# A change to a kernel

A Trainium2 kernel in raw Bass. Each change is traced through the code before it is run; then its result is given, and at the end why.

## The inputs

From the reference program:

~~~python
kernel_name = 'mk_decoder_postln_d1_seqx_r4_5dc5e0'
~~~

The reference program's inputs, by name, type and shape:

~~~text
x: float32 [4, 512, 256]
ctx_512: float32 [4, 512, 128]
L0_attn_emb_weight: float32 [32, 16]
L0_attn_qkv_w: float32 [3072, 256]
L0_attn_o_w: float32 [256, 1024]
L0_xattn_Wk: float32 [256, 256]
L0_xattn_bk: float32 [256]
L0_xattn_Wq: float32 [256, 256]
L0_xattn_bq: float32 [256]
L0_xattn_Wv: float32 [256, 256]
L0_xattn_bv: float32 [256]
L0_xattn_Wck: float32 [128, 256]
L0_xattn_bck: float32 [256]
L0_xattn_Wcq: float32 [256, 256]
L0_xattn_bcq: float32 [256]
L0_xattn_Wcv: float32 [128, 256]
L0_xattn_bcv: float32 [256]
L0_xattn_Wp: float32 [256, 256]
L0_xattn_bp: float32 [256]
L0_ffn_W1: float32 [256, 64]
L0_ffn_b1: float32 [64]
L0_ffn_W2: float32 [64, 8]
L0_ffn_b2: float32 [8]
L0_ffn_Wa: float32 [8, 256, 1024]
L0_ffn_Wb: float32 [8, 1024, 256]
~~~

## The kernel

This version passes the check below. Parts that the changes do not touch are left out, as marked.

~~~python
from contextlib import ExitStack
import numpy as np
import concourse.bass as bass
from concourse import mybir
from concourse.alu_op_type import AluOpType as ALU
ACT = mybir.ActivationFunctionType
AX = mybir.AxisListType
F32, F16, I32 = mybir.dt.float32, mybir.dt.float16, mybir.dt.int32
P = 128
B, S, C, CC = 4, 512, 256, 128
NT = S // P
KC = C // P
H1, D1 = 16, 64
PAIRS = H1 // 2
H2, D2 = 16, 16
G2 = 4
GROUPS = H2 // G2
# ... lines 18 to 21 left out
LINE = 2 * S
E, FF, RH, TOPK = 8, 1024, 64, 3
FT = FF // P
# ... lines 25 to 31 left out
DMA = 16
class Linear:
    def __init__(self, turn, per=1, plus=0):
        self.turn, self.per, self.plus = turn, per, plus
# ... lines 36 to 42 left out
    def value(self):
        v = self.turn * self.per if self.per != 1 else self.turn
        return v + self.plus if self.plus > 0 else v - -self.plus if self.plus < 0 else v
def ds(start, size):
    return bass.ds(start.value() if isinstance(start, Linear) else start, size)
def wait(engine, semaphore, value):
    if isinstance(value, int) and value <= 0:
        return
    engine.wait_ge(semaphore, value.value() if isinstance(value, Linear) else value)
# ... lines 52 to 59 left out
def semaphores(nc, ctx, phase, names):
    return {n: ctx.enter_context(nc.semaphore(f"{phase}_{n}")) for n in names.split()}
# ... lines 62 to 97 left out
            def at(step, part):
                if step // steps == s:
                    due[step % steps].append(part)
# ... lines 101 to 113 left out
def normalise(nc, ctx, name, x_acc):
    n = B * NT
    sm = semaphores(nc, ctx, name, "stats aggr small root even odd")
    mv, st, rs = (ctx.enter_context(nc.sbuf_tensor(f"{name}_{k}", shape, F32))
                  for k, shape in (("mv", [P, n, 2]), ("st", [P, n, 6]), ("rs", [P, 4, n])))
    x = [x_acc[:, t * C:(t + 1) * C] for t in range(n)]
    for t in range(n):
        nc.vector.bn_stats(st[:, t, :], x[t]).then_inc(sm["stats"], 1)
    for t in range(n):
        wait(nc.vector, sm["stats"], t + 1)
        nc.vector.bn_aggr(mv[:, t, :], st[:, t, :]).then_inc(sm["aggr"], 1)
    wait(nc.vector, sm["aggr"], n)
    nc.vector.tensor_scalar(rs[:, 0, :], mv[:, :, 1], EPS, None, ALU.add).then_inc(sm["small"], 1)
# ... lines 127 to 134 left out
    for t in range(0, n, 2):
        nc.vector.tensor_scalar(x[t], x[t], mv[:, t, 0:1], rs[:, 2, t:t + 1], ALU.subtract, ALU.mult
                                ).then_inc(sm["even"], 1)
        o = t + 1
        nc.scalar.activation(x[o], x[o], ACT.Identity, bias=rs[:, 3, o:o + 1], scale=rs[:, 2, o:o + 1]
                             ).then_inc(sm["odd"], 1)
    def wait_for(engine, tiles):
# ... lines 142 to 150 stand in the diff
            n = KC * b + k
            bank = banks[n % len(banks)]
            wait(nc.tensor, sm["out"], n + 1 - len(banks))
            for t in range(NT):
                o = (b * NT + t) * C + k * P
# ... lines 156 to 161 stand in the diff
            nc.vector.tensor_tensor(lo[:, k, b * S:(b + 1) * S], bank[:, :], h, ALU.subtract).then_inc(sm["out"], 1)
    return sm["out"]
def load_input(nc, io, ld, x_acc, ident, emb, hot):
    nc.sync.dma_start(emb, io["emb"]).then_inc(ld["bias"], DMA)
    nc.sync.dma_start(hot, io["buckets"]).then_inc(ld["bias"], DMA)
    nc.sync.dma_start(ident[:, :], io["ident"]).then_inc(ld["x"], DMA)
    nc.sync.dma_start(x_acc[:, :].rearrange("p (t c) -> p t c", c=C),
                      io["x"].rearrange("b (t p) c -> p (b t) c", p=P)).then_inc(ld["x"], DMA)
def bias_lines(nc, ld, st, banks, emb, hot, l32, l16, lines32, lines16):
    wait(nc.tensor, ld["bias"], 2 * DMA)
    for i in range(4):
        nc.tensor.matmul(banks[i][0:H1, :], emb, hot[:, i * S:(i + 1) * S], start=True, stop=True).then_inc(st["pe"], 1)
    for i in range(4):
        wait(nc.scalar, st["pe"], i + 1)
        nc.scalar.activation((*l32, *l16)[i], banks[i][0:H1, :], ACT.Copy).then_inc(st["ev"], 1)
    wait(nc.sync, st["ev"], 4)
    for i in range(2):
        nc.sync.dma_start(lines32[:, i * S:(i + 1) * S], l32[i]).then_inc(st["st"], DMA)
        nc.sync.dma_start(lines16[:, i * S:(i + 1) * S], l16[i]).then_inc(st["st"], DMA)
def attention_1(nc, io, x_acc, xhi, xlo, ident, lines32, lines16, copies32, copies16):
    with ExitStack() as ctx:
        def sb(n, shape, dt=F32):
            return ctx.enter_context(nc.sbuf_tensor(f"a1_{n}", shape, dt))
        def bank(n):
            return ctx.enter_context(nc.psum_tensor(f"a1_{n}", [P, 512], F32))
        sm = semaphores(nc, ctx, "a1", "pe_a act_a dve_a dma_a pe_b dve_b pe_rows act_rows pe_s dve_s act_s pool_p "
                                 "pe_sum dve_r pe_o act_o pe_r dve_at pe_op dve_acc bias wl wsa wsb cst wo act_at pool_at first rest rbias0 rbias1")
        whi, wlo = sb("whi", [P, KC, 3 * H1 * D1], F16), sb("wlo", [P, KC, 3 * H1 * D1], F16)
        wohi, wolo = sb("wohi", [P, PAIRS, C], F16), sb("wolo", [P, PAIRS, C], F16)
        ones = sb("ones", [P, 1])
        carrier = sb("carrier", [1, 4])
        tile = sb("tile", [P, 2 * 2 * BAND])
        rtile = [sb(f"rtile{h}", [P, BAND], F16) for h in range(2)]
        nat = [sb(f"nat{p}", [P, 4, S], F16) for p in range(2)]
        q1 = [sb(f"q1{b}", [P, 2, S], F16) for b in range(B)]
        k1 = [sb(f"k1{b}", [P, 2, S], F16) for b in range(B)]
        q2 = [sb(f"q2{b}", [D1 + 2, 2, S], F16) for b in range(B)]
        k2 = [sb(f"k2{b}", [D1 + 2, 2, S], F16) for b in range(B)]
        v = [sb(f"v{b}", [P, NT, P]) for b in range(B)]
        junk = [sb(f"junk{p}", [P, S], F16) for p in range(2)]
# ... lines 202 to 212 left out
        ld, st = semaphores(nc, ctx, "a1_ld", "x bias"), semaphores(nc, ctx, "a1_st", "pe ev st")
        emb, hot = tile[0:BUCKETS, 0:H1], tile[0:BUCKETS, H1:H1 + 2 * LINE]
        l32, l16 = [ps[0][i][0:H1, :] for i in range(2)], [junk[i][0:H1, :] for i in range(2)]
        load_input(nc, io, ld, x_acc, ident, emb, hot)
        W3 = 3 * H1 * D1
        wst = [pt[p][h][:, :, :].rearrange("p a b -> p (a b)") for p in range(2) for h in range(2)]
        half = W3 // 2
        for k in range(KC):
            for j in range(2):
                nc.sync.dma_start(wst[2 * k + j][:, 0:half], io["qkv_wT"][k * P:(k + 1) * P, j * half:(j + 1) * half]
                                  ).then_inc(sm["wl"], DMA)
        bias_lines(nc, ld, st, bank_m + bank_s, emb, hot, l32, l16, lines32, lines16)
        wost = sbias_all[:, :]
        nc.sync.dma_start(wost.rearrange("p (h c) -> p h c", c=C), io["o_wT"].rearrange("(h p) c -> p h c", p=P)
                          ).then_inc(sm["wo"], DMA)
        for b in range(B):
            nc.sync.dma_start(k2[b][D1:D1 + 2, :, :], io["select1"]).then_inc(sm["cst"], DMA)
        nc.gpsimd.memset(ones[:, :], 1.0).then_inc(sm["cst"], 1)
        wait(nc.sync, st["st"], 4 * DMA)
        def copy_lines(engine, heads, done):
            for h in heads:
                for line, copies in ((lines16, copies16), (lines32, copies32)):
                    engine.dma_start(copies[h], bass.AP(line.tensor, h * LINE, [[0, P], [1, LINE]])).then_inc(done, DMA)
        copy_lines(nc.sync, range(2), sm["first"])
        wait(nc.gpsimd, st["st"], 4 * DMA)
        copy_lines(nc.gpsimd, range(2, H1), sm["rest"])
        transposed = transposed_halves(nc, ctx, "t1", bank_a, x_acc, ident, (xhi, xlo),
                                       lambda engine, n: wait(engine, ld["x"], 2 * DMA))
        wait(nc.scalar, sm["wl"], DMA * 4)
        for k in range(KC):
            for j in range(2):
                n = 2 * k + j
                w, h, l = wst[n][:, 0:half], whi[:, k, j * half:(j + 1) * half], wlo[:, k, j * half:(j + 1) * half]
                nc.scalar.activation(h, w, ACT.Copy, scale=WS).then_inc(sm["wsa"], 1)
                wait(nc.vector, sm["wsa"], n + 1)
                nc.vector.scalar_tensor_tensor(l, w, WS, h, ALU.mult, ALU.subtract).then_inc(sm["wsb"], 1)
        wait(nc.scalar, sm["wo"], DMA)
        h, l = (w[:, :, :].rearrange("p h c -> p (h c)") for w in (wohi, wolo))
        nc.scalar.activation(h, wost, ACT.Copy, scale=WS).then_inc(sm["wsa"], 1)
        wait(nc.vector, sm["wsa"], 5)
        nc.vector.scalar_tensor_tensor(l, wost, WS, h, ALU.mult, ALU.subtract).then_inc(sm["wsb"], 1)
        wait(nc.tensor, sm["wsb"], 5)
        wait(nc.tensor, transposed, KC * B)
        wait(nc.tensor, st["ev"], 4)
        wait(nc.tensor, sm["cst"], DMA * B + 1)
        wait(nc.scalar, sm["wsb"], 5)
        wait(nc.vector, sm["wsb"], 5)
        wait(nc.vector, st["st"], 4 * DMA)
        def half_of_ring(turn):
            return (turn.value() if isinstance(turn, Linear) else turn) % 2 * (2 * BAND)
        def load_bias(turn):
            wait(nc.sync, sm["dve_s"], 8 * B * turn - 8 * B)
            wait(nc.sync, sm["bias"], 2 * DMA * turn)
            copied(turn)
            for h in range(2):
                nc.sync.dma_start(tile[:, ds(half_of_ring(turn) + h * BAND, BAND)], band(copies32, turn, h)
                                  ).then_inc(sm["bias"], DMA)
        def load_rbias(turn, h):
            wait(nc.sync, sm["dve_b"], 8 * B * turn - (0 if h else NT))
            copied(turn)
            nc.sync.dma_start(rtile[h][:, :], band(copies16, turn, h)).then_inc((sm["rbias0"], sm["rbias1"])[h], DMA)
        def copied(turn):
            if isinstance(turn, int) and turn == 0:
                wait(nc.sync, sm["first"], 2 * 2 * DMA)
            else:
                wait(nc.sync, sm["rest"], 2 * (H1 - 2) * DMA)
        def band(copies, turn, h):
            start = (turn * 2 + h) * (P * LINE) + P - 1
            start = start.value() if isinstance(start, Linear) else start
            return bass.AP(copies.tensor, start, [[LINE - 1, P], [1, BAND]])
        def plan(u, b, turn, at):
            n, p = nat[b % 2], b % 2
            xs = slice(b * S, (b + 1) * S)
            later = not (isinstance(turn, int) and turn + 1 >= PAIRS)
            def proj_qk(part, k):
# ... lines 288 to 291 left out
                w = ds(turn * P + part * H1 * D1, P)
# ... lines 293 to 298 left out
            def evacuate(part):
# ... lines 300 to 303 left out
                nc.scalar.activation(n[:, 2 * part, :], bank_a[part][:, :], ACT.Copy).then_inc(sm["act_a"], 1)
# ... lines 305 to 311 left out
                for h in range(2):
                    hi, lo = n[h * D1:(h + 1) * D1, 2 * part, :], n[h * D1:(h + 1) * D1, 2 * part + 1, :]
# ... lines 314 to 317 left out
                    for dst, src in moves:
                        nc.sync.dma_start(dst, src).then_inc(sm["dma_a"], DMA)
# ... lines 320 to 330 left out
            def store_v():
                wait(nc.scalar, sm["pe_a"], 3 * u + 3)
                wait(nc.scalar, sm["pe_o"], u - B + 1)
# ... lines 334 to 344 left out
            def maximum(j):
# ... lines 346 to 352 left out
                if b == 0 and qb == 0:
                    wait(nc.vector, (sm["rbias0"], sm["rbias1"])[h], DMA * turn + DMA)
# ... lines 355 to 357 left out
                nc.vector.tensor_tensor_reduce(junk[j % 2][:, :], bank_m[j % 2][:, :], rtile[h][:, off:off + S], 1.0,
                                               -3e38, ALU.add, ALU.max, mx[b % 2][:, qb, h:h + 1]
                                               ).then_inc(sm["dve_b"], 1)
                if b == B - 1 and qb == NT - 1 and later:
                    load_rbias(turn + 1, h)
            for j in range(8):
                at(8 + j, lambda j=j: maximum(j))
            def rows():
                if b == 1 and later:
                    load_bias(turn + 1)
                wait(nc.tensor, sm["dve_b"], 8 * u + 8)
                left = 2 * u + 4
                wait(nc.tensor, sm["dve_a"], min(left, 2 * B * PAIRS) if isinstance(u, int) else left)
                for qb in range(NT):
                    mm = nc.tensor.transpose(bank_a[1][0:2, qb * P:(qb + 1) * P], mx[p][:, qb, :], ident[:, :])
                mm.then_inc(sm["pe_rows"], 1)
                wait(nc.scalar, sm["pe_rows"], u + 1)
                wait(nc.scalar, sm["dma_a"], 12 * DMA * u + 12 * DMA)
                for h in range(2):
                    nc.scalar.activation(q2[b][D1:D1 + 2, h, :], bank_a[1][0:2, :], ACT.Copy, scale=-1 / MAXROW
                                         ).then_inc(sm["act_rows"], 1)
            at(17, rows)
            def score(j):
# ... lines 381 to 391 left out
                if b == 0 and j == 0:
                    wait(nc.vector, sm["bias"], 2 * DMA * turn + 2 * DMA)
# ... lines 394 to 396 left out
            def exponential(j):
                kb, h = divmod(j, 2)
                if j == 0:
                    wait(nc.scalar, sm["pe_o"], u - 1)
# ... lines 401 to 404 left out
                if kb > 0:
                    c = 2 * (kb - 1) + h
                    if c == 0:
                        wait(nc.gpsimd, sm["pe_sum"], 2 * u - 2)
# ... lines 409 to 411 left out
                    nc.gpsimd.tensor_tensor(ps[p][h][:, :], pt[p][h][:, 0, :] if kb == 1 else ps[p][h][:, :],
                                            pt[p][h][:, kb, :], ALU.add).then_inc(sm["pool_p"], 1)
            def pv(kb):
                if kb == 0:
                    wait(nc.tensor, sm["act_o"], u)
# ... lines 417 to 420 left out
                if kb == NT - 1:
                    mm.then_inc(sm["pe_o"], 1)
# ... lines 423 to 427 left out
            def sums(h):
                wait(nc.tensor, sm["pool_p"], 6 * u + 5 + h)
                if h == 0:
                    wait(nc.tensor, sm["dve_acc"], 2 * u)
# ... lines 432 to 434 left out
                mm.then_inc(sm["pe_sum"], 1)
            def invert():
                wait(nc.vector, sm["pe_sum"], 2 * u + 2)
                nc.vector.reciprocal(r[p][:, :, :].rearrange("p a b -> p (a b)"), bank_p[:, 0:2 * NT]
                                     ).then_inc(sm["dve_r"], 1)
                wait(nc.scalar, sm["pe_o"], u + 1)
                wait(nc.scalar, sm["dve_at"], u)
                nc.scalar.activation(osb[:, :], bank_o[:, :], ACT.Copy).then_inc(sm["act_o"], 1)
            def spread():
                wait(nc.tensor, sm["dve_r"], u + 1)
# ... lines 445 to 449 left out
                mm.then_inc(sm["pe_r"], 1)
            def normalise():
                wait(nc.vector, sm["pe_r"], u + 1)
                wait(nc.vector, sm["act_o"], u + 1)
                nc.vector.tensor_tensor(a32[p][:, :], bank_p[:, :], osb[:, :], ALU.mult).then_inc(sm["dve_at"], 1)
            def split_a():
                wait(nc.scalar, sm["dve_at"], u + 1)
                wait(nc.scalar, sm["pe_op"], 2 * u - 2)
                nc.scalar.activation(a16[p][:, 0, :], a32[p][:, :], ACT.Copy).then_inc(sm["act_at"], 1)
                wait(nc.gpsimd, sm["act_at"], u + 1)
                nc.gpsimd.tensor_tensor(a16[p][:, 1, :], a32[p][:, :], a16[p][:, 0, :], ALU.subtract
                                        ).then_inc(sm["pool_at"], 1)
            def project_out(i):
                wait(nc.tensor, *((sm["pool_at"], u + 1) if i == 0 else (sm["dve_acc"], 2 * u + 1)))
# ... lines 464 to 469 left out
                mm.then_inc(sm["pe_op"], 1)
                wait(nc.vector, sm["pe_op"], 2 * u + i + 1)
                o = (b * NT + 2 * i) * C
                nc.vector.scalar_tensor_tensor(x_acc[:, o:o + 2 * C], bank_p[:, :], 1 / QS, x_acc[:, o:o + 2 * C],
                                               ALU.mult, ALU.add).then_inc(sm["dve_acc"], 1)
# ... lines 475 to 487 left out
def context_transposed(nc, ctx, banks, raw, loaded, ident, chi, clo):
    sm = semaphores(nc, ctx, "ctx", "pe hi lo")
    wait(nc.tensor, loaded, DMA)
    for b in range(B):
# ... lines 492 to 497 left out
        nc.scalar.activation(h, banks[b % 2][:, :], ACT.Copy).then_inc(sm["hi"], 1)
        wait(nc.vector, sm["hi"], b + 1)
        nc.vector.tensor_tensor(clo[:, b * S:(b + 1) * S], banks[b % 2][:, :], h, ALU.subtract).then_inc(sm["lo"], 1)
# ... lines 501 to 504 left out
def attention_2(nc, io, x_acc, xhi, xlo, chi, clo, ident, y, wp, vb, added):
    with ExitStack() as ctx:
        def sb(n, shape, dt=F32):
            return ctx.enter_context(nc.sbuf_tensor(f"a2_{n}", shape, dt))
        def bank(n):
            return ctx.enter_context(nc.psum_tensor(f"a2_{n}", [P, 512], F32))
        sm = semaphores(nc, ctx, "a2", "pe_a act_a act_v act_vall pe_vall dve_a dma_a dma_m pe_b dve_b pe_rows act_rows pe_s act_s pe_o act_o pe_t "
# ... lines 512 to 514 left out
        braw, bias = sb("braw", [P, 2, GROUPS]), sb("bias", [P, 2, GROUPS])
# ... lines 516 to 530 left out
        for i in range(2):
            nc.sync.dma_start(raw[i], io["w2"][:, i * (W2 // 2):(i + 1) * (W2 // 2)]).then_inc(sm["ld"], DMA)
        nc.sync.dma_start(braw[:, :, :], io["b2"]).then_inc(sm["ld"], DMA)
        for dst, name in ((tri_k, "tri_k"), (tri_q, "tri_q"), (identm, "identm")):
            nc.sync.dma_start(dst[:, :], io[name]).then_inc(sm["cst"], DMA)
        for b in range(B):
            nc.sync.dma_start(k[b][3 * PG:, :, :, :], io["select2"]).then_inc(sm["cst"], DMA)
# ... lines 538 to 541 left out
        nc.sync.dma_start(bp[:, :], bass.AP(io["bp"].tensor, 0, [[0, P], [1, C]])).then_inc(sm["ld_out"], DMA)
        ready = normalise(nc, ctx, "t2", x_acc)
        done_c = context_transposed(nc, ctx, bank_m, craw, sm["ld_ctx"], ident, chi, clo)
        wait(nc.scalar, sm["ld"], 3 * DMA)
        for i in range(2):
            part = slice(i * (W2 // 2), (i + 1) * (W2 // 2))
            nc.scalar.activation(whi[:, part], raw[i], ACT.Copy, scale=WS).then_inc(sm["wsa"], 1)
            wait(nc.vector, sm["wsa"], i + 1)
            nc.vector.scalar_tensor_tensor(wlo[:, part], raw[i], WS, whi[:, part], ALU.mult, ALU.subtract
                                           ).then_inc(sm["wsb"], 1)
        nc.vector.tensor_scalar(bias[:, :, :], braw[:, :, :], WS, None, ALU.mult).then_inc(sm["bias"], 1)
        done_x = transposed_halves(nc, ctx, "t2", bank_a + bank_s, x_acc, ident, (xhi, xlo), ready)
        wait(nc.gpsimd, sm["ld_out"], 3 * DMA)
        nc.gpsimd.tensor_tensor(vb[:, :], bvs[:, 0, :], bvs[:, 1, :], ALU.add).then_inc(sm["vb"], 1)
# ... lines 556 to 560 left out
        wait(nc.tensor, sm["wsb"], 2)
        wait(nc.tensor, done_c, B)
        wait(nc.tensor, done_x, KC * B)
        wait(nc.tensor, sm["cst"], (3 + B) * DMA)
        wait(nc.scalar, sm["wsb"], 2)
        wait(nc.scalar, sm["bias"], 1)
        wait(nc.vector, sm["bias"], 1)
        wait(nc.sync, sm["zero"], 2 * B)
        def product(out, parts, first=True, last=True):
# ... lines 570 to 573 left out
        for b in range(B):
            for i in range(NT):
# ... lines 576 to 587 left out
                nc.scalar.activation(vall[b][:, 2 * i:2 * i + 2, :].rearrange("p a c -> p (a c)"), bank_v[:, :],
                                     ACT.Copy, scale=1 / WS).then_inc(sm["act_vall"], 1)
# ... lines 590 to 593 left out
        def plan(u, b, turn, at):
# ... lines 595 to 605 left out
            def high(x):
                wait(nc.scalar, sm["pe_a"], 2 * u + 1 + x)
                if x == 0:
                    wait(nc.scalar, sm["dma_a"], MOVES * DMA * u - MOVES * DMA)
                    wait(nc.scalar, sm["dma_m"], MOVES_M * DMA * u - MOVES_M * DMA)
                nc.scalar.activation(n[:, x, :], bank_a[x][:, :], ACT.Identity, bias=bias[:, x, ds(turn, 1)]
                                     ).then_inc(sm["act_a"], 1)
            def low(x):
                wait(nc.vector, sm["act_a"], 2 * u + 1 + x)
                nc.vector.scalar_tensor_tensor(n[:, 2 + x, :], bank_a[x][:, :], bias[:, x, ds(turn, 1)], n[:, x, :],
                                               ALU.add, ALU.subtract).then_inc(sm["dve_a"], 1)
            def hand_on():
# ... lines 618 to 621 left out
                hi, lo = n[:, 0:2, :], n[:, 2:4, :]
                moves = []
                for i, (qhalf, khalf) in enumerate(((hi, hi), (lo, hi), (hi, lo))):
                    for pair in range(G2 // 2):
                        moves.append((q[b][i * PG:(i + 1) * PG, pair, :, :], qhalf[pair * PG:(pair + 1) * PG]))
# ... lines 627 to 629 left out
                for dst, src in moves[:MOVES_M]:
                    nc.sync.dma_start(dst, src).then_inc(sm["dma_m"], DMA)
                for dst, src in moves[MOVES_M:]:
                    nc.sync.dma_start(dst, src).then_inc(sm["dma_a"], DMA)
            def take_v():
                wait(nc.scalar, sm["pe_o"], 8 * u - 8 * B + 8)
                nc.scalar.activation(v[b][:, :, 0:D2].rearrange("p (a h) d -> p a h d", h=G2),
                                     vall[b][:, :, ds(turn * CG, CG)].rearrange("p a (h d) -> p a h d", h=G2),
                                     ACT.Copy).then_inc(sm["act_v"], 1)
            at(0, lambda: proj_qk(0, 0))
            at(4, lambda: proj_qk(0, 1))
            at(6, lambda: high(0))
            at(8, lambda: low(0))
            at(16, lambda: proj_qk(1, 0))
            at(20, lambda: proj_qk(1, 1))
            at(24, lambda: proj_qk(1, 2))
            at(26, lambda: high(1))
            at(28, lambda: low(1))
            at(28, hand_on)
            at(30, take_v)
            def maximum(j):
                x, qb, h = j // 16, j // G2 % NT, j % G2
# ... lines 652 to 665 left out
            def rows(x):
                wait(nc.tensor, sm["dve_b"], 32 * u + 16 * x + 16)
                if x == 0:
                    left = 2 * u + 4
                    wait(nc.tensor, sm["dve_a"], min(left, 2 * B * GROUPS) if isinstance(u, int) else left)
                wait(nc.tensor, sm["act_rows"], 2 * u + x)
                for qb in range(NT):
                    mm = nc.tensor.transpose(bank_a[1][0:G2, qb * P:(qb + 1) * P], mx[p][:, x * NT + qb, :],
                                             ident[:, :])
                mm.then_inc(sm["pe_rows"], 1)
                wait(nc.scalar, sm["pe_rows"], 2 * u + x + 1)
                if x == 0:
                    wait(nc.scalar, sm["dma_m"], MOVES_M * DMA * u + MOVES_M * DMA)
                nc.scalar.activation(q[b][3 * PG:, :, x, :], bank_a[1][0:G2, :].unsqueeze(1).to_broadcast([G2, 2, S]),
                                     ACT.Copy, scale=-1 / MAXROW).then_inc(sm["act_rows"], 1)
            def score(j):
                x, kb, h = j // 16, j // G2 % NT, j % G2
                first = kb * P if x == 0 else 0
# ... lines 684 to 694 left out
                if h == 0:
                    wait(nc.scalar, sm["pe_o"], 8 * u + j // G2 - 1)
# ... lines 697 to 699 left out
            def pv(g):
                x, kb = divmod(g, NT)
                first = kb * P if x == 0 else 0
# ... lines 703 to 707 left out
                for h in range(G2):
                    mm = nc.tensor.matmul(bank_o[x][h * 2 * D2:(h + 1) * 2 * D2, first:],
                                          v[b][:, (x * NT + kb) * G2 + h, :], pt[g % 2][:, h, first:],
                                          start=kb == 0, stop=kb == NT - 1)
                mm.then_inc(sm["pe_o"], 1)
            for j in range(32):
                at(43 + j, lambda j=j: maximum(j))
            for j in range(32):
                at(65 + j, lambda j=j: score(j))
            at(62, lambda: rows(0))
            at(76, lambda: rows(1))
            for g in range(8):
                at(70 + 4 * g, lambda g=g: pv(g))
            def out_of_bank(x):
                wait(nc.scalar, sm["pe_o"], 8 * u + 4 * x + 4)
                nc.scalar.activation(osb[x][:, :], bank_o[x][:, :], ACT.Copy).then_inc(sm["act_o"], 1)
            def turn_back(x):
                wait(nc.tensor, sm["act_o"], 2 * u + x + 1)
                for qb in range(NT):
                    mm = nc.tensor.transpose(bank_o[x][:, qb * P:(qb + 1) * P], osb[x][:, qb * P:(qb + 1) * P],
                                             ident[:, :])
                mm.then_inc(sm["pe_t"], 1)
            def weigh(x):
                turned = bank_o[x][:, :].rearrange("p (a d) -> p a d", d=2 * D2)
                wait(nc.vector, sm["pe_t"], 2 * u + x + 1)
                nc.vector.reciprocal(r[x][:, :], turned[:, :, D2]).then_inc(sm["dve_r"], 1)
                wait(nc.vector, sm["dve_r"], 2 * u + x + 1)
# ... lines 735 to 739 left out
            def add():
                wait(nc.vector, sm["dve_y"], 2 * u + 2)
                yt = [ys[x][:, :, :].rearrange("p (t h) d -> p t (h d)", t=NT) for x in range(2)]
                nc.vector.tensor_tensor(y[:, b * NT:(b + 1) * NT, ds(turn * CG, CG)], yt[0], yt[1], ALU.add
                                        ).then_inc(sm["dve_sum"], 1)
            at(84, lambda: out_of_bank(0))
            at(86, lambda: turn_back(0))
            at(88, lambda: weigh(0))
            at(100, lambda: out_of_bank(1))
            at(102, lambda: turn_back(1))
            at(104, lambda: weigh(1))
            at(106, add)
        schedule(nc, GROUPS * B, B, 32, (1, 2, 3, 0), plan, peeled=1)
        nc.all_engine_barrier()
def output_2(nc, x_acc, ident, y, wp, vb, ready):
    with ExitStack() as ctx:
        sm = semaphores(nc, ctx, "o2", "pe_t act_t pe_p dve_p")
        yt = [ctx.enter_context(nc.sbuf_tensor(f"o2_yt{i}", [P, KC, S], F32)) for i in range(2)]
        tb = [ctx.enter_context(nc.psum_tensor(f"o2_t{i}", [P, S], F32)) for i in range(2 * KC)]
        pb = [ctx.enter_context(nc.psum_tensor(f"o2_p{i}", [P, 2, C], F32)) for i in range(4)]
        def turn(b):
            for k in range(KC):
                n = KC * b + k
                wait(nc.tensor, sm["act_t"], n + 1 - 2 * KC)
                for t in range(NT):
                    mm = nc.tensor.transpose(tb[n % 4][:, t * P:(t + 1) * P], y[:, b * NT + t, k * P:(k + 1) * P],
                                             ident[:, :])
# ... lines 767 to 772 left out
        for b in range(B):
# ... lines 774 to 776 left out
            for i in range(2):
                bank = pb[(2 * b + i) % 4]
                wait(nc.tensor, sm["dve_p"], 2 * b + i - 3)
                for t in range(2):
                    tok = slice((2 * i + t) * P, (2 * i + t + 1) * P)
                    for k in range(KC):
                        mm = nc.tensor.matmul(bank[:, t, :], yt[b % 2][:, k, tok], wp[:, k, :], start=k == 0,
# ... lines 784 to 786 left out
                wait(nc.vector, ready, b + 1)
                o = (b * NT + 2 * i) * C
                nc.vector.tensor_tensor(x_acc[:, o:o + 2 * C], bank[:, :, :].rearrange("p t c -> p (t c)"),
                                        x_acc[:, o:o + 2 * C], ALU.add).then_inc(sm["dve_p"], 1)
        nc.all_engine_barrier()
def router(nc, io, x_acc, ident, halves, wbc, chosen):
    with ExitStack() as ctx:
# ... lines 794 to 800 stand in the diff
        top, p, den = sb("top", [B, 2]), sb("p", [B, E]), sb("den", [B, 2])
        gt, eq, rank, sel = sb("gt", [B, E, E]), sb("eq", [B, E, E]), sb("rank", [B, E]), sb("sel", [B, TOPK, E])
        pick, best, tot = sb("pick", [B, 2, TOPK, E]), sb("best", [B, 2, TOPK]), sb("tot", [B, 2])
        spread = sb("spread", [B, 2, B, TOPK])
        bank = ctx.enter_context(nc.psum_tensor("rt_bank", [P, 512], F32))
        loads = ((w1[:, :, :], io["W1"].rearrange("(k p) h -> p k h", p=P)), (b1[:, :], io["b1"]), (w2[:, :], io["W2b"]),
                 (ahead[:, :, :], io["ahead"]), (place[:, :, :], io["place"]), (number[:, :], io["number"]),
# ... lines 808 to 842 stand in the diff
            ins.then_inc(sm["v"], 1)
            wait(nc.vector, sm["v"], count[0])
        v = nc.vector
        then(v.tensor_reduce(top[:, 0:1], bank[0:B, 32:32 + E], AX.X, ALU.max))
# ... lines 847 to 853 stand in the diff
        then(v.reciprocal(den[:, 1:2], den[:, 0:1]))
        then(v.tensor_scalar(p[:, :], p[:, :], den[:, 1:2], None, ALU.mult))
        mine, other = p[:, :].unsqueeze(2).to_broadcast([B, E, E]), p[:, :].unsqueeze(1).to_broadcast([B, E, E])
        then(v.tensor_tensor(gt[:, :, :], other, mine, ALU.is_gt))
        then(v.tensor_tensor(eq[:, :, :], other, mine, ALU.is_equal))
        then(v.tensor_tensor(eq[:, :, :], eq[:, :, :], ahead[:, :, :], ALU.mult))
        then(v.tensor_tensor(gt[:, :, :], gt[:, :, :], eq[:, :, :], ALU.add))
        then(v.tensor_reduce(rank[:, :], gt[:, :, :], AX.X, ALU.add))
        then(v.tensor_tensor(sel[:, :, :], rank[:, :].unsqueeze(1).to_broadcast([B, TOPK, E]), place[:, :, :],
                             ALU.is_equal))
        for i, what in enumerate((p, number)):
            then(v.tensor_tensor(pick[:, i, :, :], sel[:, :, :], what[:, :].unsqueeze(1).to_broadcast([B, TOPK, E]),
                                 ALU.mult))
            then(v.tensor_reduce(best[:, i, :], pick[:, i, :, :], AX.X, ALU.add))
        then(v.tensor_reduce(tot[:, 0:1], best[:, 0, :], AX.X, ALU.add))
        then(v.reciprocal(tot[:, 1:2], tot[:, 0:1]))
        then(v.tensor_scalar(best[:, 0, :], best[:, 0, :], tot[:, 1:2], None, ALU.mult))
        for i in range(2):
            then(v.tensor_tensor(spread[:, i, :, :], own[:, :, :], best[:, i, :].unsqueeze(1).to_broadcast([B, B, TOPK]),
                                 ALU.mult))
        wait(nc.tensor, sm["v"], count[0])
# ... lines 875 to 881 stand in the diff
def experts(nc, io, x_acc, xhi, xlo, wbc, chosen):
    with ExitStack() as ctx:
        def sb(n, shape, dt=F32):
            return ctx.enter_context(nc.sbuf_tensor(f"ex_{n}", shape, dt))
        sm = semaphores(nc, ctx, "ex", "wa0 wa1 wa2 wb0 wb1 wb2 hi lo pe_up act_h hh hl pe_down acc")
        arrived, arrived_b = [[sm[f"{w}{k}"] for k in range(TOPK)] for w in ("wa", "wb")]
        HALF = KC * FF
        raw = [sb(f"raw{k}", [P, 2 * HALF]) for k in range(TOPK)]
        whi = [sb(f"whi{k}", [P, 2 * HALF], F16) for k in range(TOPK)]
        wlo = [sb(f"wlo{k}", [P, 2 * HALF], F16) for k in range(TOPK)]
        h = [sb(f"h{k}", [P, S]) for k in range(4)]
        hh = [sb(f"hh{k}", [P, FT, S], F16) for k in range(2 + 1)]
        hl = [sb(f"hl{k}", [P, FT, S], F16) for k in range(2 + 1)]
        up = [ctx.enter_context(nc.psum_tensor(f"ex_up{k}", [P, S], F32)) for k in range(4)]
# ... lines 896 to 898 left out
        def load(u, k, turn):
# ... lines 900 to 904 left out
            nc.sync.dma_start(raw[k][:, HALF:].rearrange("p (k c) -> p k c", k=FT), wb).then_inc(arrived_b[k], DMA)
            for _ in range(FT):
                yield
        def split(u, k, turn):
            wait(nc.scalar, arrived[k], DMA * turn + DMA)
            wait(nc.scalar, sm["pe_down"], NT * u - NT * TOPK + NT)
            for c in range(CUTS):
# ... lines 912 to 914 left out
                nc.scalar.activation(whi[k][:, part], raw[k][:, part], ACT.Copy, scale=WS).then_inc(sm["hi"], 1)
                yield
                wait(nc.vector, sm["hi"], CUTS * u + c + 1)
# ... lines 918 to 920 left out
        def upward(u, k, turn):
            wait(nc.tensor, sm["lo"], CUTS * u + CUTS // 2)
            for f in range(FT + 3):
                if f < FT:
                    wait(nc.tensor, sm["act_h"], FT * u + f - 3)
# ... lines 926 to 931 left out
                if 1 <= f <= FT:
                    i = f - 1
                    wait(nc.scalar, sm["pe_up"], FT * u + i + 1)
                    wait(nc.scalar, sm["hl"], FT * u + i - 3)
                    nc.scalar.activation(h[i % 4][:, :], up[i % 4][:, :], ACT.Gelu_apprx_tanh, scale=1 / WS
                                         ).then_inc(sm["act_h"], 1)
                if 2 <= f <= FT + 1:
                    i = f - 2
                    wait(nc.scalar, sm["act_h"], FT * u + i + 1)
                    nc.scalar.activation(hh[k][:, i, :], h[i % 4][:, :], ACT.Copy).then_inc(sm["hh"], 1)
                if 3 <= f <= FT + 2:
                    i = f - 3
                    wait(nc.vector, sm["hh"], FT * u + i + 1)
                    nc.vector.tensor_tensor(hl[k][:, i, :], h[i % 4][:, :], hh[k][:, i, :], ALU.subtract
                                            ).then_inc(sm["hl"], 1)
                yield
        def downward(u, k, turn):
            wait(nc.tensor, sm["hl"], FT * u + FT)
            wait(nc.tensor, sm["lo"], CUTS * u + CUTS)
            for t in range(NT):
                wait(nc.tensor, sm["acc"], NT * u + t + 1)
                tok = slice(t * P, (t + 1) * P)
                steps = [(a, w, f) for f in range(FT) for a, w in ((hh, whi), (hh, wlo), (hl, whi))]
                for i, (a, w, f) in enumerate(steps):
                    mm = nc.tensor.matmul(down[t][:, :], a[k][:, f, tok], w[k][:, HALF + f * C:HALF + (f + 1) * C],
                                          start=i == 0, stop=i == len(steps) - 1)
                    if i == len(steps) // 2:
                        yield
                mm.then_inc(sm["pe_down"], 1)
                wait(nc.vector, sm["pe_down"], NT * u + t + 1)
                wait(nc.vector, sm["acc"], NT * u + t + 1)
                x = x_acc[:, ds(turn * (NT * C) + t * C, C)]
                nc.vector.scalar_tensor_tensor(x, down[t][:, :], wbc[:, ds(u, 1)], x, ALU.mult, ALU.add
# ... lines 965 to 969 left out
def norm_and_store(nc, x_acc, out):
    with ExitStack() as ctx:
        ready = normalise(nc, ctx, "ns", x_acc)
        sm = semaphores(nc, ctx, "ns", "st")
        for b in range(B):
            ready(nc.sync, NT * b + NT)
            nc.sync.dma_start(out[b:b + 1].rearrange("b (t p) c -> p (b t) c", p=P),
                              x_acc[:, b * (NT * C):(b + 1) * (NT * C)].rearrange("p (t c) -> p t c", t=NT)
                              ).then_inc(sm["st"], DMA)
        wait(nc.sync, sm["st"], DMA * B)
        nc.all_engine_barrier()
def decoder_layer(nc, io, out, upto=9):
    nc.disable_value_cache = True
    lines32 = nc.dram_tensor("lines32", (H1, LINE), F32, kind="Internal").ap()
    lines16 = nc.dram_tensor("lines16", (H1, LINE), F16, kind="Internal").ap()
    copies32 = nc.dram_tensor("copies32", (H1, P, LINE), F32, kind="Internal").ap()
    copies16 = nc.dram_tensor("copies16", (H1, P, LINE), F16, kind="Internal").ap()
    with ExitStack() as ctx:
        x_acc = ctx.enter_context(nc.sbuf_tensor("x_acc", [P, B * NT * C], F32))
        ident = ctx.enter_context(nc.sbuf_tensor("ident", [P, P], F32))
        with ExitStack() as halves:
            xhi = halves.enter_context(nc.sbuf_tensor("xhi", [P, KC, B * S], F16))
            xlo = halves.enter_context(nc.sbuf_tensor("xlo", [P, KC, B * S], F16))
            if upto >= 1:
                attention_1(nc, io, x_acc, xhi, xlo, ident, lines32, lines16, copies32, copies16)
            if upto >= 2:
                with ExitStack() as second:
                    chi = second.enter_context(nc.sbuf_tensor("chi", [P, B * S], F16))
                    clo = second.enter_context(nc.sbuf_tensor("clo", [P, B * S], F16))
                    y = second.enter_context(nc.sbuf_tensor("y", [P, B * NT, C], F32))
                    wp = second.enter_context(nc.sbuf_tensor("wp", [P, KC, C], F32))
                    vb = second.enter_context(nc.sbuf_tensor("vb", [P, KC], F32))
                    with nc.semaphore("bp_added") as added:
# ... lines 1003 to 1013 left out
        else:
            with nc.semaphore("done") as done:
                nc.sync.dma_start(out.rearrange("b (t p) c -> p (b t) c", p=P),
                                  x_acc[:, :].rearrange("p (t c) -> p t c", c=C)).then_inc(done, DMA)
                wait(nc.sync, done, DMA)
# ... lines 1019 to 1078 left out
~~~

## The check

Each version is built for the chip and then run in the instruction-level simulator with its race detector on. The run must end, and the outputs must be finite and agree with the reference within bounds. A version can fail by a data race, a semaphore race, a deadlock, NaN or inf, wrong values, a read of memory that it has not written, or a refusal by the build. The simulator fills memory that was never written with NaN and refuses most reads of bytes that still belong to an earlier tile.

## Change 1, to the kernel above

~~~diff
--- before.py
+++ after.py
@@ -142,9 +142,9 @@
         wait(engine, sm["even"], tiles // 2)
         wait(engine, sm["odd"], tiles // 2)
     return wait_for
-def transposed_halves(nc, ctx, name, banks, x_acc, ident, halves, ready):
+def transposed_halves(nc, ctx, name, banks, x_acc, ident, halves, ready, totals=None):
     hi, lo = halves
-    sm = semaphores(nc, ctx, name, "pe hi out")
+    sm = semaphores(nc, ctx, name, "pe hi out total")
     for b in range(B):
         ready(nc.tensor, NT * b + NT)
         for k in range(KC):
@@ -156,6 +156,10 @@
                 mm = nc.tensor.transpose(bank[:, t * P:(t + 1) * P], x_acc[:, o:o + P], ident[:, :])
             mm.then_inc(sm["pe"], 1)
             wait(nc.scalar, sm["pe"], n + 1)
+            if totals is not None:
+                wait(nc.vector, sm["pe"], n + 1)
+                nc.vector.tensor_reduce(totals[:, k * B + b:k * B + b + 1], bank[:, :], AX.X, ALU.add
+                                        ).then_inc(sm["total"], 1)
             h = hi[:, k, b * S:(b + 1) * S]
             nc.scalar.activation(h, bank[:, :], ACT.Copy).then_inc(sm["hi"], 1)
             wait(nc.vector, sm["hi"], n + 1)
@@ -794,7 +798,7 @@
         def sb(n, shape):
             return ctx.enter_context(nc.sbuf_tensor(f"rt_{n}", shape, F32))
         sm = semaphores(nc, ctx, "rt", "ld one pe act v twice")
-        mean, w1, b1, w2 = sb("mean", [P, 1]), sb("w1", [P, KC, RH]), sb("b1", [RH, 1]), sb("w2", [RH + 1, E])
+        totals, w1, b1, w2 = sb("totals", [P, KC * B]), sb("w1", [P, KC, RH]), sb("b1", [RH, 1]), sb("w2", [RH + 1, E])
         pooled, ht, one = sb("pooled", [P, KC * B]), sb("ht", [RH + 1, B]), sb("one", [B, P])
         ahead, place, number = sb("ahead", [B, E, E]), sb("place", [B, TOPK, E]), sb("number", [B, E])
         own = sb("own", [B, B, TOPK])
@@ -808,35 +812,26 @@
                  (own[:, :, :], io["own"]))
         for dst, src in loads:
             nc.sync.dma_start(dst, src).then_inc(sm["ld"], DMA)
-        nc.gpsimd.memset(mean[:, :], 1 / S).then_inc(sm["one"], 1)
         nc.gpsimd.memset(one[:, :], 1.0).then_inc(sm["one"], 1)
         nc.vector.memset(ht[RH:RH + 1, :], 1.0).then_inc(sm["one"], 1)
         ready = normalise(nc, ctx, "t3", x_acc)
-        ready(nc.tensor, B * NT)
         for e in (nc.tensor, nc.scalar, nc.vector):
             wait(e, sm["ld"], len(loads) * DMA)
-        wait(nc.tensor, sm["one"], 3)
-        for k in range(KC):
-            for b in range(B):
-                for t in range(NT):
-                    o = (b * NT + t) * C + k * P
-                    mm = nc.tensor.matmul(bank[:, k * B + b:k * B + b + 1], x_acc[:, o:o + P], mean[:, :],
-                                          start=t == 0, stop=t == NT - 1)
-        mm.then_inc(sm["pe"], 1)
-        wait(nc.scalar, sm["pe"], 1)
-        nc.scalar.activation(pooled[:, :], bank[:, 0:KC * B], ACT.Copy).then_inc(sm["act"], 1)
+        wait(nc.tensor, sm["one"], 2)
+        xp = [ctx.enter_context(nc.psum_tensor(f"rt_xp{i}", [P, S], F32)) for i in range(6)]
+        transposed = transposed_halves(nc, ctx, "t3", xp, x_acc, ident, halves, ready, totals)
+        wait(nc.scalar, transposed, KC * B)
+        nc.scalar.activation(pooled[:, :], totals[:, :], ACT.Copy, scale=1 / S).then_inc(sm["act"], 1)
         wait(nc.tensor, sm["act"], 1)
         for k in range(KC):
             mm = nc.tensor.matmul(bank[0:RH, 16:16 + B], w1[:, k, :], pooled[:, k * B:(k + 1) * B], start=k == 0,
                                   stop=k == KC - 1)
         mm.then_inc(sm["pe"], 1)
-        wait(nc.scalar, sm["pe"], 2)
+        wait(nc.scalar, sm["pe"], 1)
         nc.scalar.activation(ht[0:RH, :], bank[0:RH, 16:16 + B], ACT.Tanh, bias=b1[:, :]).then_inc(sm["act"], 1)
         wait(nc.tensor, sm["act"], 2)
         nc.tensor.matmul(bank[0:B, 32:32 + E], ht[:, :], w2[:, :], start=True, stop=True).then_inc(sm["pe"], 1)
-        xp = [ctx.enter_context(nc.psum_tensor(f"rt_xp{i}", [P, S], F32)) for i in range(6)]
-        transposed = transposed_halves(nc, ctx, "t3", xp, x_acc, ident, halves, ready)
-        wait(nc.vector, sm["pe"], 3)
+        wait(nc.vector, sm["pe"], 2)
         count = [0]
         def then(ins):
             count[0] += 1
@@ -847,7 +842,6 @@
         then(v.tensor_scalar(top[:, 1:2], top[:, 0:1], -1.0, None, ALU.mult))
         wait(nc.scalar, sm["v"], count[0])
         nc.scalar.activation(p[:, :], bank[0:B, 32:32 + E], ACT.Exp, bias=top[:, 1:2]).then_inc(sm["act"], 1)
-        wait(nc.scalar, transposed, KC * B)
         nc.scalar.activation(x_acc[:, :], x_acc[:, :], ACT.Copy, scale=2.0).then_inc(sm["twice"], 1)
         wait(v, sm["act"], 3)
         then(v.tensor_reduce(den[:, 0:1], p[:, :], AX.X, ALU.add))
@@ -875,7 +869,7 @@
         n = B * TOPK
         nc.tensor.matmul(bank[:, 64:64 + 2 * n], one[:, :], spread[:, :, :, :].rearrange("p i b k -> p (i b k)"),
                          start=True, stop=True).then_inc(sm["pe"], 1)
-        wait(v, sm["pe"], 4)
+        wait(v, sm["pe"], 3)
         then(v.tensor_scalar(wbc[:, :], bank[:, 64:64 + n], 1 / WS, None, ALU.mult))
         then(v.tensor_copy(chosen[:, :], bank[0:1, 64 + n:64 + 2 * n]))
         nc.all_engine_barrier()
~~~

### Trace

1. Hunks in order.
- Hunk 1: `transposed_halves` gains `totals=None` and a fourth semaphore, `total`.
- Hunk 2: when totals is given, VectorE waits for `pe` at n + 1 and reduces `bank[:, :]` into one column of totals, incrementing `total`.
- Hunk 3: the router's `mean` [128, 1] becomes `totals` [128, 8].
- Hunk 4: the memset of mean, the mean matmuls, one `ready(nc.tensor, ...)` and the pooled evacuation from PSUM go. The xp banks and the transposes move ahead of the router matmuls, and pooled comes from totals with scale 1/S. The `one` wait drops from 3 to 2, and the `pe` waits from 2 to 1 and from 3 to 2.
- Hunk 5: the later `wait(nc.scalar, transposed, KC * B)` goes.
- Hunk 6: the last `pe` wait drops from 4 to 3.

2. Signature and names. The attention calls pass no totals, so they only gain an unused semaphore. The router call passes totals eighth, in its position. `mean` has no remaining use in the printed router lines. Nothing waits for `total`, so it can block nothing; whether some access needed that wait is taken up in steps 4 and 5.

3. Indices and shapes. For b = 0, k = 0 the column is 0; for b = 0, k = 1 it is 4; for b = 1, k = 0 it is 1; for b = 3, k = 1 it is 7. All eight columns of [128, 8] are written once. The consumer `pooled[:, k * B:(k + 1) * B]` takes columns 0 to 3 for k = 0 and 4 to 7 for k = 1, the same layout. Each bank is [128, 512] fp32, with channels on partitions and the 512 tokens of batch b along the free axis. The sum times 1/512 is therefore the mean over tokens, as the removed matmuls gave. The reduce reads one PSUM tensor and writes SBUF, along the free dimension, which VectorE may do.

4. Are all totals there when ScalarE reads them? The reader follows `wait(nc.scalar, transposed, KC * B)`, where `transposed` is `out`. For n = 7, VectorE issues the reduce, waits for `hi` at 8, then issues the subtract that increments `out` to 8. The Trainium skill's VectorE page says the next op does not start until the pipe empties, but warns that this drain is not a data-visibility fence. `total` is not waited for directly. The measured stale reads there concern the immediately following VectorE op. Here the reader is another engine, behind the completion of a later 512-column instruction on a strict FIFO queue, so this is a weak point rather than a shown fault.

5. Who else touches the bank while the reduce reads it? Run n = 0. TensorE writes four 128-column transposes into xp0 and the last increments `pe` to 1. ScalarE has `wait(nc.scalar, sm["pe"], n + 1)`, then `nc.scalar.activation(h, bank[:, :], ACT.Copy)`, reading all 128 partitions and 512 columns of xp0. VectorE has `wait(nc.vector, sm["pe"], n + 1)`, then `tensor_reduce(..., bank[:, :], ...)`, reading the same. Both are released by the same increment.

6. Is there another edge between those two reads? ScalarE waits for nothing that the reduce increments; `total` has no waiter. VectorE's `wait(nc.vector, sm["hi"], n + 1)` stands after the reduce, so it holds back only the subtract. In the old loop that wait came before VectorE's only read of the bank, which put the two engines in sequence. The new read sits on the wrong side of it.

7. Do two reads matter? The Trainium skill's PSUM page says that two engines on one bank and quadrant at once raise `PSUM_COLLISION`, ScalarE reads against VectorE reads included, and that colliding readers mostly get wrong data. The hardware does not arbitrate. Here all four quadrants of one bank are shared. The memory bytes are only read, but the bank access is unordered.

8. Could timing keep them apart? For n = 0 both engines have passed the `ld` wait. TensorE reached the transposes through `even` and `odd`, so both engines' normalisation work feeding that batch is complete. Later normalise tiles may still occupy one engine, which could shift the first pair.

A middle trip, n = 4, uses xp4: VectorE finishes the subtract of n = 3 after `hi` reaches 4, while ScalarE may already be on n = 4 as soon as `pe` is 5. The reduce of n = 4 can then start while that activation is still reading.

At n = 6 the bank is xp0 again, and TensorE's `wait(nc.tensor, sm["out"], n + 1 - len(banks))` asks for 1. Since VectorE's subtract of n = 0 follows its reduce in the FIFO and follows `hi` at 1, reuse by TensorE is ordered on that side. At n = 7, xp1, the same unordered pair of reads occurs. Nothing but chance of speed separates any of the eight pairs.

9. Remaining counts. `one` gets one increment from GpSimd and one from VectorE, total 2, matching the wait. `pe` in the router gets 1 from the W1 matmul, 2 from the W2 matmul and 3 from the spread matmul, matching waits 1, 2 and 3. `act` gets 1 for pooled, 2 for tanh and 3 for exp, matching `wait(v, sm["act"], 3)`. No deadlock follows: the transposes need `ld`, `one`, `ready` and `out`, none of which depends on the router matmuls.

10. The removed `ready` and transposed waits. Inside the helper, `ready(nc.tensor, NT * b + NT)` reaches 16 at b = 3, so TensorE still waits for all tiles. The doubling of `x_acc` on ScalarE follows `wait(nc.scalar, transposed, KC * B)` earlier in the same queue, so all transposes have read `x_acc` first. PSUM holds `rt_bank` plus six xp banks, seven of eight. `totals` holds 28 bytes more per partition than `mean` did.

11. Weighing. Values, counts, space and initialisation trace through. The fault is the pair in steps 5 to 8: VectorE's reduce and ScalarE's copy of the same PSUM bank, both released by `pe`, with no edge between them, on every one of the eight trips. The forecast is that the race detector reports this PSUM bank conflict. The remaining doubt is whether it counts two reads; the totals dependence of step 4 is a lesser risk of the same kind.

Verdict before the run: it fails with a data race (chance of passing: 27 in 100).

### Result

The version failed with a data race.

~~~text
PsumBankConflict: PSUM bank conflict (core 0): Activation READ(rt_xp0) and the earlier DVE READ(rt_xp0) both use PSUM bank 1, partitions 0-31, and nothing orders them: the earlier instruction is DVE instruction #1964 and engine Activation is only synchronized with DVE instructions through #1957.
Prior Instruction I-14816 : DVE TensorReduce wait:S[t3_pe]>=1 out=[dt.float32@rt_totals_set:[[8, 128], [1, 1]]] in=[dt.float32@rt_xp0_set:[[512, 128], [1, 512]]] op=AluOpType.add axis=AxisListType.X  update:S[t3_total]++1
Current Instruction I-14817 : ACT Activation wait:S[t3_pe]>=1 out=[dt.float16@xhi3_set:[[4096, 128], [1, 512]]] in=[dt.float32@rt_xp0_set:[[512, 128], [1, 512]], 0, 1, 0] func=ActivationFunctionType.Copy  update:S[t3_hi]++1
~~~

## Trying a fix

Steps 5 to 7 found it: at n = 0 `t3_pe` >= 1 releases both DVE #1964 and the Activation, which knows DVE only through #1957, onto `rt_xp0`. ScalarE must wait for `total`, which also covers step 4.

~~~diff
--- before.py
+++ after.py
@@ -161,4 +161,5 @@
                 nc.vector.tensor_reduce(totals[:, k * B + b:k * B + b + 1], bank[:, :], AX.X, ALU.add
                                         ).then_inc(sm["total"], 1)
+                wait(nc.scalar, sm["total"], n + 1)
             h = hi[:, k, b * S:(b + 1) * S]
             nc.scalar.activation(h, bank[:, :], ACT.Copy).then_inc(sm["hi"], 1)
~~~

Each ScalarE copy now follows the reduce of its bank, and VectorE's subtract still follows the copy through `hi`, so all eight trips are ordered. The reduce needs only `pe` and earlier VectorE work, so the new wait closes no cycle; its counts run from 1 to 8. After the eighth, ScalarE also has a direct edge to every column of `totals`. The remaining risk is a hidden fault in the moved router code or a rounding change in the expert choice. Chance of passing: 90 in 100.

The patched version passed the check.

The pass confirms that the missing edge was the only fault the check found; the patched version was not run on a chip. The patch cures it and keeps the totals. It gives up one overlap: ScalarE's copy of n now also waits, through the reduce, for VectorE's subtract of n - 1, although that uses another bank. A wait on ScalarE is not the only order that would do, so "must" was too strong: the reduce could instead stand between `wait(nc.vector, sm["hi"], n + 1)` and the subtract, behind the finished copy.

## Why change 1 failed

The rule is the message's, and the Trainium skill's PSUM page backs it: two engines on one bank and quadrant need an order, even when both only read. Before the change, VectorE's subtract was its one read of the bank and stood behind `hi`, which the finished copy raises. A chip would be exposed too: that page reports `PSUM_COLLISION` for this pair, with mostly wrong data. No chip run is shown.

The trace in hindsight. The forecast was right. Steps 5 and 6 decided it.

Step 2 is false in "passes totals eighth": in `transposed_halves(nc, ctx, "t3", xp, x_acc, ident, halves, ready, totals)` it is the ninth argument, which still matches the ninth parameter, so nothing follows from the slip.

The result settles step 11's doubt: the checker counts two reads. Step 4's weak point is not settled for the failing version, whose message concerns the first trip's bank and not `totals`. In the patched version ScalarE has waited for `total` at 8 before that read, so the question no longer arises.

To carry over. When an engine gains an access to a PSUM bank, even a read, check that semaphores order it against every other engine's access to the same bank and 32-partition quadrant, reads included. A shared wait on the producer does not order two readers: one of them must wait, directly or through other waits, for the other's completion.
